# A change to a kernel

A Trainium2 kernel in Tile for eight cores. Each change is traced through the code before it is run; then its result is given, and at the end why.

## The inputs

From the reference program:

~~~python
kernel_name = 'mk_conv_attn_hybrid_d2_conv_nhwc128_r2_4745e6'
~~~

The reference program's inputs, by name, type and shape, before any split over the cores:

~~~text
x: bfloat16 [8, 32, 32, 64]
L0_conv_kernel: bfloat16 [3, 3, 64, 64]
L0_conv_bias: bfloat16 [64]
L0_conv_offset_w: bfloat16 [3, 3, 64, 18]
L0_conv_offset_b: bfloat16 [18]
L1_attn_Wq: bfloat16 [64, 64]
L1_attn_bq: bfloat16 [64]
L1_attn_Wk: bfloat16 [64, 64]
L1_attn_bk: bfloat16 [64]
L1_attn_Wv: bfloat16 [64, 64]
L1_attn_bv: bfloat16 [64]
L1_ffn_gate_w: bfloat16 [32, 64]
L1_ffn_gate_b: bfloat16 [32]
L1_ffn_weight1: bfloat16 [32, 65, 256]
L1_ffn_weight2: bfloat16 [32, 257, 64]
~~~

## The kernel

This version passes the check below.

~~~python
import contextlib
import numpy as np
import ml_dtypes
from concourse import bass, mybir
from concourse.libnrt import PhysicalAddress
from concourse.replica_groups import get_dma_mask_from_physical, logical_to_physical_core_id
ACT = mybir.ActivationFunctionType
ALU = mybir.AluOpType
AX = mybir.AxisListType
BF = mybir.dt.bfloat16
F32 = mybir.dt.float32
I32 = mybir.dt.int32
NA, NX = 6, 19
NPIX = NA * NX
NR = NA + NX
G1 = 18 + 4 * NR
G0 = 5 * NR
GW = 248
NT = 8
def input_shard_spec():
    return {"x": (("core_a", "core_b", "hbm"), None, None, None)}
def _tap_row(k):
    return 18 + NR * (k - 5) if k >= 5 else NR * k
def _consts():
    bf = ml_dtypes.bfloat16
    p = np.arange(128)
    maskq = np.where(p[None, :] > p[:, None], -1e12, 0.0)
    same = (p[None, :] % 32 == p[:, None] % 32).astype(np.float32)
    masks = np.concatenate([maskq, maskq.T, same], axis=1).astype(np.float32).astype(bf)
    sel = np.zeros((128, 9, 128), np.float32)
    coord = np.zeros((128, GW + 1024), np.float32)
    for o in range(18):
        coord[32 + o, o] = 1.0
    for k in range(9):
        r0 = _tap_row(k)
        kx = k % 3
        col0 = r0 if k >= 5 else G1 + r0
        for a in range(NA):
            sel[r0 + a, k, a * NX:(a + 1) * NX] = 1.0
            coord[0, col0 + a] = 2 - a
            coord[1, col0 + a] = 1.0
            coord[32 + 2 * k, col0 + a] = 1.0
        for xi in range(NX):
            sel[r0 + NA + xi, k, xi:NPIX:NX] = 1.0
            coord[0, col0 + NA + xi] = kx - 1 - xi
            coord[2, col0 + NA + xi] = 1.0
            coord[32 + 2 * k + 1, col0 + NA + xi] = 1.0
    pos = np.arange(1024)
    h, w = pos // 32, pos % 32
    coord[0, GW:] = 1.0
    coord[1, GW:] = h % 2
    coord[2, GW:] = np.where(w < 16, w, w - 13)
    coord[32:50, GW:] = 1.0
    return masks, sel.reshape(128, -1).astype(bf), coord.astype(bf)
REACH = 2.0
def _general_consts():
    p = np.arange(128)
    pos = np.arange(1024)
    hw = np.stack([pos // 32, pos % 32]).astype(np.float32)
    pick = np.zeros((64, 18, 128), np.float32)
    for r in range(18):
        pick[r, r] = 1.0
        pick[32 + r % 2, r] = 1.0
    base = np.zeros((128, 9, 9), np.float32)
    for k in range(9):
        for t in range(8):
            base[:, k, t] = k // 3 - 1 - (4 * t + p // 32)
        base[:, k, 8] = k % 3 - 1 - p % 32
    return hw, pick.reshape(64, -1), base.reshape(128, -1)
def _general_deform(tc, nc, t1, x_tok, gp, rep, crd, ones, cbias, kernel):
    PE, DVE, SC, GP, SY = nc.tensor, nc.vector, nc.scalar, nc.gpsimd, nc.sync
    d_hw, d_pick, d_base = (nc.inline_tensor(c, name=n) for c, n in zip(_general_consts(), ("c_hw", "c_pick", "c_base")))
    kf = kernel.rearrange("y x c f -> (y x) c f")
    with tc.tile_pool(name="gsb", bufs=1) as gb, tc.tile_pool(name="gwk", bufs=2) as gw, tc.psum_pool(name="gps", bufs=1) as gs:
        offs = gb.tile([64, 1024], F32, name="g_offs")
        DVE.memset(offs[:], 0.0)
        SY.dma_start(out=offs[32:34, :], in_=d_hw[:, :])
        zero = gb.tile([128, 512], BF, name="g_zero")
        DVE.memset(zero[:], 0.0)
        gn = gb.tile([64, 32, 32], BF, name="g_gn")
        DVE.tensor_copy(gn[:], gp[0:64, 3:35, 1:33])
        gnf = gn[:].rearrange("c h w -> c (h w)")
        for hf in range(2):
            D = gs.tile([128, 512], F32, name="g_D", tag="d0", bufs=2)
            r0 = 3 + 16 * hf
            PE.matmul(D[:], lhsT=crd[:, 0:128], rhs=crd[:, GW + 512 * hf:GW + 512 * hf + 512], start=True, stop=False)
            for ch in range(6):
                ky, xo = ch % 3, (0 if ch < 3 else 2)
                PE.matmul(D[:], lhsT=rep[:, ch, 0:128], rhs=gp[:, r0 + ky - 1:r0 + ky + 15, xo:xo + 32], start=False, stop=(ch == 5))
            DVE.tensor_copy(offs[0:18, hf * 512:(hf + 1) * 512], D[0:18, :])
        acc = gs.tile([128, NT, 64], F32, name="g_acc", tag="a", bufs=1)
        PE.matmul(acc[:], lhsT=ones[:, 0:128], rhs=cbias[:].unsqueeze(1).to_broadcast([128, NT, 64]), start=True, stop=True)
        DVE.tensor_add(t1[:], acc[:], x_tok[:, :, 0, :])
        with tc.For_i(0, 9, 1) as k:
            pick = gb.tile([64, 2, 128], F32, name="g_pick")
            SY.dma_start(out=pick[:].rearrange("r a n -> r (a n)"), in_=d_pick[:, bass.ds(k * 256, 256)])
            base = gb.tile([128, 9], F32, name="g_base")
            SY.dma_start(out=base[:], in_=d_base[:, bass.ds(k * 9, 9)])
            wk = gb.tile([64, 64], BF, name="g_wk")
            SY.dma_start(out=wk[:].unsqueeze(1), in_=kf[bass.ds(k, 1)].rearrange("k c f -> c k f"))
            def hat(D, bias, name):
                h = gw.tile([128, 512], F32, name=name)
                SC.activation(h[:], D[:], ACT.Abs, bias=bias)
                DVE.tensor_scalar(h[:], h[:], 1.0, 1.0, op0=ALU.min, op1=ALU.subtract)
                return h
            yp = gs.tile([128, NT, 64], F32, name="g_yp", tag="y", bufs=1)
            for t in range(NT):
                PE.matmul(yp[:, t, :], lhsT=gnf[:, t * 128:(t + 1) * 128], rhs=wk[:], start=True, stop=True)
            Y = gb.tile([128, NT, 64], BF, name="g_Y")
            DVE.tensor_copy(Y[:], yp[:])
            ac = gs.tile([128, NT, 64], F32, name="g_ac", tag="a", bufs=1)
            PE.matmul(ac[:], lhsT=zero[:, 0:128], rhs=zero[:], start=True, stop=False)
            for hf in range(2):
                Dd = []
                for a in range(2):
                    D = gs.tile([128, 512], F32, name=f"g_D{a}", tag=f"d{a}", bufs=2)
                    PE.matmul(D[:], lhsT=pick[:, a, :], rhs=offs[:, hf * 512:(hf + 1) * 512], start=True, stop=True)
                    Dd.append(D)
                hx = hat(Dd[1], base[:, 8:9], "g_hx")
                for t in range(NT):
                    hy = hat(Dd[0], base[:, t:t + 1], "g_hy")
                    Sg = gw.tile([128, 512], BF, name="g_S")
                    DVE.tensor_mul(Sg[:], hy[:], hx[:])
                    for j in range(4):
                        PE.matmul(ac[:, 4 * hf + j, :], lhsT=Sg[:, j * 128:(j + 1) * 128], rhs=Y[:, t, :], start=False,
                                  stop=(hf == 1 and t == NT - 1 and j == 3))
            DVE.tensor_add(t1[:], t1[:], ac[:])
def kernel(tc, ins, outs):
    nc = tc.nc
    PE, DVE, SC, GP, SY = nc.tensor, nc.vector, nc.scalar, nc.gpsimd, nc.sync
    masks, sel, coord = _consts()
    d_mask = nc.inline_tensor(masks, name="c_mask")
    d_sel = nc.inline_tensor(sel, name="c_sel")
    d_coord = nc.inline_tensor(coord, name="c_coord")
    out = outs[0][:]
    ins = {k: v[:] for k, v in ins.items()}
    with tc.tile_pool(name="sb", bufs=1) as sb, tc.tile_pool(name="wk", bufs=3) as wk:
        SC.preload_act_table_set("natural_log_exp_and_others")
        x_tok = sb.tile([128, NT, 2, 64], BF, name="x_tok")
        xs = ins["x"].rearrange("b h w c -> (b h w) c").rearrange("(j p) c -> p j c", p=128)
        SY.dma_start(out=x_tok[:, 0:4, 0, :], in_=xs[:, 0:4])
        SC.dma_start(out=x_tok[:, 4:8, 0, :], in_=xs[:, 4:8])
        ow = sb.tile([128, 6, 18], BF, name="ow")
        off_w = ins["L0_conv_offset_w"]
        SY.dma_start(out=ow[0:64, 0:3, :], in_=off_w[:, 0].rearrange("y c o -> c y o"))
        SY.dma_start(out=ow[64:128, 0:3, :], in_=off_w[:, 1].rearrange("y c o -> c y o"))
        SY.dma_start(out=ow[0:64, 3:6, :], in_=off_w[:, 2].rearrange("y c o -> c y o"))
        ident = sb.tile([128, 128], BF, name="ident")
        GP.memset(ident[:], 1.0)
        GP.affine_select(ident[:], ident[:], pattern=[[-1, 128]], compare_op=ALU.is_equal, fill=0.0, base=0, channel_multiplier=1)
        ident = ident[:]
        obr = sb.tile([64, 1], BF, name="obr")
        GP.dma_start(out=obr[32:50, :], in_=ins["L0_conv_offset_b"].unsqueeze(1))
        crd = sb.tile([128, GW + 1024], BF, name="crd")
        GP.dma_start(out=crd[:], in_=d_coord[:, :])
        prt = sb.tile([64, 2, 32, 2], F32, name="prt")
        GP.memset(prt[:], 1.0 / 2048)
        GP.affine_select(prt[:], prt[:], pattern=[[0, 2], [-2, 32], [0, 2]], compare_op=ALU.is_ge, fill=0.0, base=0, channel_multiplier=1)
        GP.affine_select(prt[:], prt[:], pattern=[[0, 2], [2, 32], [0, 2]], compare_op=ALU.is_ge, fill=0.0, base=1, channel_multiplier=-1)
        selt = sb.tile([128, 9, 128], BF, name="selt")
        SY.dma_start(out=selt[:], in_=d_sel[:, :].rearrange("p (k n) -> p k n", k=9))
        ones = sb.tile([128, 512], BF, name="ones")
        DVE.memset(ones[:], 1.0)
        nones = sb.tile([128, 128], BF, name="nones")
        DVE.memset(nones[:], -1.0)
        eps = sb.tile([128, 1], F32, name="eps")
        DVE.memset(eps[:], 1e-5)
        rep = sb.tile([128, 6, GW], BF, name="rep")
        DVE.memset(rep[64:128, 3:6, :], 0.0)
        DVE.memset(rep[:, :, G1 + G0:], 0.0)
        gp = sb.tile([128, 38, 34], BF, name="gp")
        DVE.memset(gp[:], 0.0)
        w2 = sb.tile([128, 2, 3, 64], BF, name="w2")
        DVE.memset(w2[:], 0.0)
        cbias = sb.tile([128, 64], BF, name="cbias")
        DVE.memset(cbias[:], 0.0)
        wqkv = sb.tile([128, 3, 64], BF, name="wqkv")
        DVE.memset(wqkv[64:128], 0.0)
        gwT = sb.tile([128, 32], BF, name="gwT")
        DVE.memset(gwT[64:128], 0.0)
        ker = ins["L0_conv_kernel"]
        w01 = sb.tile([128, 3, 64], BF, name="w01")
        for hf in range(2):
            SY.dma_start(out=w01[64 * hf:64 * hf + 64], in_=ker[hf].rearrange("x c f -> c x f"))
            SY.dma_start(out=w2[64 * hf:64 * hf + 64, hf], in_=ker[2].rearrange("x c f -> c x f"))
        SY.dma_start(out=cbias[0:1, :], in_=ins["L0_conv_bias"].unsqueeze(0))
        cb = sb.tile([128, 384], BF, name="cb")
        SY.dma_start(out=cb[:], in_=d_mask[:, :])
        maskq, maskk, same = cb[:, 0:128], cb[:, 128:256], cb[:, 256:384]
        for n, (a, b) in enumerate((("L1_attn_Wq", "L1_attn_bq"), ("L1_attn_Wk", "L1_attn_bk"), ("L1_attn_Wv", "L1_attn_bv"))):
            SY.dma_start(out=wqkv[0:64, n, :], in_=ins[a])
            SY.dma_start(out=wqkv[64:65, n, :], in_=ins[b].unsqueeze(0))
        gw = sb.tile([32, 64], BF, name="gw")
        for t in range(2):
            SY.dma_start(out=gw[16 * t:16 * t + 16], in_=ins["L1_ffn_gate_w"][t::2])
        gbr = sb.tile([128, 32], BF, name="gbr")
        SY.dma_start(out=gbr[64:65, :], in_=ins["L1_ffn_gate_b"].unsqueeze(0))
        w1t = sb.tile([128, 16, 256], BF, name="w1t")
        for t in range(2):
            SY.dma_start(out=w1t[64 * t:64 * t + 64], in_=ins["L1_ffn_weight1"][t::2, 0:64].rearrange("e d h -> d e h"))
        b1 = sb.tile([32, 256], BF, name="b1")
        for t in range(2):
            SY.dma_start(out=b1[16 * t:16 * t + 16], in_=ins["L1_ffn_weight1"][t::2, 64, :])
        w2t = sb.tile([128, 2, 32, 64], BF, name="w2t")
        for ch in range(2):
            SY.dma_start(out=w2t[:, ch], in_=ins["L1_ffn_weight2"][:, ch * 128:(ch + 1) * 128, :].rearrange("e p o -> p e o"))
        b2 = sb.tile([32, 64], BF, name="b2")
        for t in range(2):
            SY.dma_start(out=b2[16 * t:16 * t + 16], in_=ins["L1_ffn_weight2"][t::2, 256, :])
        def replicate(eng, dst, src):
            P = src.shape[0]
            eng.tensor_copy(dst[:, :, 0:18], src)
            for c0, k0, nk in ((18, 5, 4), (G1, 0, 5)):
                v = dst[:, :, c0:c0 + nk * NR].rearrange("p n (k r) -> p n k r", k=nk)
                s = src[:, :, 2 * k0:2 * (k0 + nk)].rearrange("p n (k t) -> p n k t", t=2)
                eng.tensor_copy(v[:, :, :, 0:NA], s[:, :, :, 0:1].to_broadcast([P, 3, nk, NA]))
                eng.tensor_copy(v[:, :, :, NA:NR], s[:, :, :, 1:2].to_broadcast([P, 3, nk, NX]))
        replicate(GP, rep[:, 0:3], ow[:, 0:3])
        replicate(DVE, rep[0:64, 3:6], ow[0:64, 3:6])
        obf = sb.tile([64, 1], F32, name="obf")
        GP.tensor_copy(obf[32:50], obr[32:50])
        crm = GP.tensor_scalar(crd[32:50, 0:GW], crd[32:50, 0:GW], obf[32:50], None, op0=ALU.mult)
        ev = [sb.tile([128, 7, 256], BF, name=f"ev{h}") for h in range(2)]
        nT = sb.tile([128, 1024], BF, name="nT")
        n2T = sb.tile([128, 1024], BF, name="n2T")
        with tc.issue_after(crm.ins):
            for z in (nT, n2T):
                GP.memset(z[64:128, :], 0.0)
                GP.memset(z[64:65, :], 1.0)
        S = sb.tile([NPIX, 9, 1024], BF, name="S")
        win = sb.tile([128, 66, 64], BF, name="win")
        lnh = [sb.tile([128, 1024], BF, name=f"lnh{g}") for g in range(2)]
        gh = sb.tile([128, 39 * NX], BF, name="gh")
        GP.memset(gh[:, 38 * NX:], 0.0)
        t1 = sb.tile([128, NT, 64], F32, name="t1")
        far = sb.tile([18, 1024], BF, name="far")
        farb = sb.tile([128, 1], BF, name="farb")
        fari = sb.tile([1, 1], I32, name="fari")
        vaug = sb.tile([128, NT, 65], BF, name="vaug")
        t2 = sb.tile([128, NT, 64], BF, name="t2")
        t2T = sb.tile([64, 1024], BF, name="t2T")
        n1 = sb.tile([128, NT, 64], BF, name="n1")
        n2 = sb.tile([128, NT, 64], BF, name="n2")
        uT = sb.tile([128, 1024], BF, name="uT")
        Msb = sb.tile([128, 128], BF, name="Msb")
        wT = sb.tile([64, 2, 65], BF, name="wT")
        cand = sb.tile([32, 4, 8], F32, name="cand")
        samef = sb.tile([128, 128], F32, name="samef")
        onesf = sb.tile([128, 64], F32, name="onesf")
        pld = sb.tile([128, 32], BF, name="pld")
        eye2 = sb.tile([128, 64], BF, name="eye2")
        ot4 = sb.tile([128, 4, 32], BF, name="ot4")
        own = sb.tile([128, 2, 16], F32, name="own")
        Abig = sb.tile([128, 4, 256], BF, name="Abig")
        with tc.issue_after(crm.ins):
            GP.memset(vaug[:, :, 64:65], 1.0)
            GP.memset(Msb[:], 0.0)
            GP.tensor_copy(gwT[64:65, :].rearrange("p (t m) -> p t m", t=2), gbr[64:65, :].rearrange("p (m t) -> p t m", t=2))
            GP.tensor_copy(samef[:], same)
            GP.memset(onesf[:], 1.0)
            GP.memset(pld[:], 0.0)
            GP.tensor_copy(eye2[0:64], ident[0:64, 0:64])
            GP.tensor_copy(eye2[64:128], ident[64:128, 64:128])
            GP.memset(own[:], 0.0)
            for t in range(2):
                GP.memset(own[64 * t:64 * t + 64, t], 1.0)
            GP.memset(Abig[:], 0.0)
            for e in ev:
                GP.memset(e[:], 0.0)
        def rstd(dst, var):
            SC.activation(dst, var, ACT.Ln, bias=eps[:])
            SC.activation(dst, dst, ACT.Exp, scale=-0.5)
        mxs = sb.tile([128, NT, 2], F32, name="mxs")
        dms = sb.tile([128, NT, 128], BF, name="dms")
        def moments(hf):
            a = 4 * hf
            mvt = wk.tile([128, 4, 2], F32, name="lnmv")
            rs = wk.tile([128, 4], F32, name="lnrs")
            sts = [wk.tile([128, 6], F32, name="lnst", bufs=4) for i in range(4)]
            for i in range(5):
                if i < 4:
                    DVE.bn_stats(sts[i][:], t1[:, a + i])
                if i:
                    DVE.bn_aggr(mvt[:, i - 1], sts[i - 1][:])
            rstd(rs[:], mvt[:, :, 1])
            return mvt, rs
        def normed(hf, mvt, rs):
            a = 4 * hf
            if hf:
                nb = wk.tile([128, 4], F32, name="lnnb")
                DVE.scalar_tensor_tensor(nb[:], mvt[:, :, 0], -1.0, rs[:], op0=ALU.mult, op1=ALU.mult)
            for i in range(4):
                if i == 1 and hf:
                    SC.activation(n1[:, a + i], t1[:, a + i], ACT.Identity, bias=nb[:, i:i + 1], scale=rs[:, i:i + 1])
                else:
                    (GP if i == 3 else DVE).tensor_scalar(n1[:, a + i], t1[:, a + i], mvt[:, i, 0:1], rs[:, i:i + 1], op0=ALU.subtract, op1=ALU.mult)
        def flip(hf, bank):
            a = 4 * hf
            tp = bank([64, 512], BF, "tp")
            for i in range(4):
                PE.transpose(tp[:, i * 128:(i + 1) * 128], n1[:, a + i], ident)
            DVE.tensor_copy(nT[0:64, hf * 512:(hf + 1) * 512], tp[:])
        def queries(hf, bank):
            for n, c0 in enumerate((768, 512) if hf else (256, 0)):
                up = bank([128, 256], F32, "up")
                PE.matmul(up[:], lhsT=Msb[:], rhs=nT[:, c0:c0 + 256], start=True, stop=True)
                (SC.copy if hf or n else DVE.tensor_copy)(uT[:, c0:c0 + 256], up[:])
        def values(hf, bank):
            a, b = 4 * hf, 4 * hf + 4
            vp = bank([128, 4, 64], F32, "vp")
            for i in range(4):
                PE.matmul(vp[:, i, :], lhsT=nT[:, (a + i) * 128:(a + i + 1) * 128], rhs=wqkv[:, 2, :], start=True, stop=True)
            SC.copy(vaug[:, a:b, 0:64], vp[:])
        scs = {}
        def peak(q, bank, part=None):
            nk = q + 1
            if not part:
                scs[q] = bank([128, 1024], F32, "sc")
            sc = scs[q]
            for n, c in enumerate(range(0, nk, 4)):
                if part not in (None, n):
                    continue
                ce = min(c + 4, nk)
                PE.matmul(sc[:, c * 128:ce * 128], lhsT=uT[:, q * 128:(q + 1) * 128], rhs=nT[:, c * 128:ce * 128], start=True, stop=(q >= ce))
                if q < ce:
                    PE.matmul(sc[:, q * 128:ce * 128], lhsT=ident, rhs=maskq, start=False, stop=True)
            if part != 0:
                DVE.tensor_reduce(mxs[:, q, 0:1], sc[:, 0:nk * 128], axis=AX.X, op=ALU.max)
        def diag(q):
            SC.activation(dms[:, q], ident, ACT.Copy, scale=mxs[:, q, 0:1])
        def early(bank, mom):
            normed(0, *mom)
            flip(0, bank)
            queries(0, bank)
        with tc.psum_pool(name="psA", bufs=1) as ps:
            def bank(shape, dt, name, tag="v", bufs=2):
                return ps.tile(shape, dt, name=name, tag=tag, bufs=bufs)
            def warm(n, src):
                wm = bank([128, 512], F32, "wm", "c", 1)
                for _ in range(n):
                    PE.matmul(wm[:], lhsT=ones[:, 0:128], rhs=src, start=True, stop=True)
            warm(6, ones[:])
            xsq = sb.tile([128, NT, 64], BF, name="xsq")
            for hf in range(2):
                a, b = 4 * hf, 4 * hf + 4
                SC.activation(xsq[:, a:b], x_tok[:, a:b, 0, :], ACT.Square)
                DVE.tensor_copy(x_tok[:, a:b, 1, :], x_tok[:, a:b, 0, :])
            xTa = bank([128, 12, 32], BF, "xTa", "x", 1)
            xTb = bank([128, 20, 32], BF, "xTb", "d", 2)
            sums = bank([64, 2], F32, "sums")
            for j in range(NT):
                PE.matmul(sums[:, 0:1], lhsT=x_tok[:, j, 0, :], rhs=ones[:, 0:1], start=(j == 0), stop=(j == NT - 1))
            for j in range(NT):
                sqm = PE.matmul(sums[:, 1:2], lhsT=xsq[:, j], rhs=ones[:, 0:1], start=(j == 0), stop=(j == NT - 1))
            mv = sb.tile([64, 2], F32, name="mv")
            DVE.tensor_copy(mv[:], sums[:])
            gst = bank([128, 2], F32, "gst")
            gmm = PE.matmul(gst[:], lhsT=prt[:].rearrange("p a b c -> p (a b c)"), rhs=mv[:], start=True, stop=True)
            with tc.issue_after(sqm.ins):
                warm(2, ones[:])
            for j in range(NT):
                PE.transpose(xTa[:, 4 * j:4 * j + 4] if j < 3 else xTb[:, 4 * j - 12:4 * j - 8], x_tok[:, j].rearrange("p a c -> p (a c)"), ident)
            gm = sb.tile([128, 4], F32, name="gm")
            DVE.tensor_copy(gm[:, 0:1], gst[:, 0:1])
            DVE.scalar_tensor_tensor(gm[:, 1:2], gm[:, 0:1], gm[:, 0:1], gst[:, 1:2], op0=ALU.mult, op1=ALU.subtract)
            SC.activation(gm[:, 2:3], gm[:, 1:2], ACT.Ln, bias=eps[:], scale=-1.0)
            SC.activation(gm[:, 2:3], gm[:, 2:3], ACT.Exp, scale=-0.5)
            DVE.scalar_tensor_tensor(gm[:, 3:4], gm[:, 0:1], -1.0, gm[:, 2:3], op0=ALU.mult, op1=ALU.mult)
            with tc.issue_after(gmm.ins):
                warm(7, ones[:])
            for p0, xo in ((0, 1), (64, 0)):
                pr = slice(p0, p0 + 64)
                SC.activation(gp[pr, 3:15, xo:xo + 32], xTa[pr], ACT.Identity, bias=gm[pr, 3:4], scale=gm[pr, 2:3])
                DVE.tensor_scalar(gp[pr, 15:35, xo:xo + 32], xTb[pr], gm[pr, 0:1], gm[pr, 2:3], op0=ALU.subtract, op1=ALU.mult)
            def offsets(hf):
                cs = slice(hf * 512, (hf + 1) * 512)
                for g, c0 in enumerate((G1, 0)):
                    D = bank([128, 512], F32, "D", "d", 2)
                    r0 = 3 + 16 * hf
                    PE.matmul(D[:], lhsT=crd[:, c0:c0 + 128], rhs=crd[:, GW + 512 * hf:GW + 512 * hf + 512], start=True, stop=False)
                    for ch in range(6):
                        ky = ch % 3
                        xo = 0 if ch < 3 else 2
                        PE.matmul(D[:], lhsT=rep[:, ch, c0:c0 + 128],
                                  rhs=gp[:, r0 + ky - 1:r0 + ky + 15, xo:xo + 32], start=False, stop=(ch == 5))
                    mn = wk.tile([128, 512], F32, name="mn")
                    dc = wk.tile([128, 512], F32, name="dc")
                    DVE.tensor_scalar(dc[:].bitcast(I32), D[:].bitcast(I32), 0x7FFFFFFF, None, op0=ALU.bitwise_and)
                    DVE.tensor_scalar(mn[:], dc[:], 1.0 - 2.0 ** -24, None, op0=ALU.min)
                    SC.activation(lnh[g][:, cs], mn[:], ACT.Ln, bias=1.0, scale=-1.0)
                    if g == 1:
                        GP.tensor_scalar(far[:, cs], dc[0:18, :], REACH, None, op0=ALU.is_gt)
            def windows(q0, q1):
                for q in range(q0, q1):
                    n = min(8, 33 - q * 8)
                    wp = bank([128, 8, 128], BF, "wp", "x", 1)
                    for i in range(n):
                        r = q * 8 + i
                        PE.transpose(wp[:, i, :], gh[:, r * NX:r * NX + 128], ident)
                    DVE.tensor_copy(win[:, q * 16:q * 16 + 2 * n, :].rearrange("p a b -> p (a b)"), wp[:, 0:n, :].rearrange("p a b -> p (a b)"))
            val01 = sb.tile([128, NT, 3, 128], BF, name="val01")
            val2 = sb.tile([128, 4, 3, 128], BF, name="val2")
            Sv = S[:].rearrange("q k (h w) -> q k h w", h=32)
            def sampling(hf, ks=range(9)):
                cs = slice(hf * 512, (hf + 1) * 512)
                for k in ks:
                    L = bank([128, 512], F32, "L", "l", 2)
                    PE.matmul(L[:], lhsT=selt[:, k, :], rhs=lnh[k // 5][:, cs], start=True, stop=True)
                    SC.activation(S[:, k, cs], L[0:NPIX, :], ACT.Exp)
            def gather_conv(hf):
                cps = bank([128, 4, 64], F32, "cps", "c", 1)
                PE.matmul(cps[:], lhsT=ones[:, 0:128], rhs=cbias[:].unsqueeze(1).to_broadcast([128, 4, 64]), start=True, stop=False)
                def sample(dst, po, t, ky):
                    dv = dst[po:po + 64].rearrange("c x (b w) -> c x b w", b=4)
                    for ii in range(2):
                        i = 2 * t + ii
                        for j in range(2):
                            PE.matmul(dv[:, :, 2 * ii:2 * ii + 2, 16 * j:16 * j + 16], lhsT=win[0:NPIX, (2 * i + ky) * 2 + j, :],
                                      rhs=Sv[:, 3 * ky:3 * ky + 3, 2 * i:2 * i + 2, 16 * j:16 * j + 16], start=True, stop=True)
                for t in range(4 * hf, 4 * hf + 4):
                    v01 = bank([128, 3, 128], F32, "v01")
                    for ky in range(2):
                        sample(v01, 64 * ky, t, ky)
                    (SC.copy if hf and t % 2 else DVE.tensor_copy)(val01[:, t], v01[:])
                    for kx in range(3):
                        PE.matmul(cps[:, t - 4 * hf, :], lhsT=val01[:, t, kx, :], rhs=w01[:, kx, :], start=False, stop=False)
                for s in (2 * hf, 2 * hf + 1):
                    v2 = bank([128, 3, 128], F32, "v2", "d", 2)
                    for t in (2 * s, 2 * s + 1):
                        sample(v2, 64 * (t % 2), t, 2)
                    (SC.copy if hf else DVE.tensor_copy)(val2[:, s], v2[:])
                    for t in (2 * s, 2 * s + 1):
                        for kx in range(3):
                            PE.matmul(cps[:, t - 4 * hf, :], lhsT=val2[:, s, kx, :], rhs=w2[:, t % 2, kx, :], start=False, stop=(kx == 2 and t % 4 == 3))
                a, b = 4 * hf, 4 * hf + 4
                DVE.tensor_add(t1[:, a:b], cps[:], x_tok[:, a:b, 0, :])
            gh3 = gh[:, 0:38 * NX].rearrange("p (h w) -> p h w", w=NX)
            offsets(0)
            DVE.tensor_copy(gh3[0:64], gp[0:64, :, 1:1 + NX])
            DVE.tensor_copy(gh3[64:128], gp[64:128, :, 13:13 + NX])
            windows(0, 5)
            sampling(0)
            offsets(1)
            gather_conv(0)
            xbank = lambda shape, dt, name: bank(shape, dt, name, "x", 1)
            for n in range(2):
                wtp = xbank([64, 65], BF, "wtp")
                PE.transpose(wtp[:], wqkv[0:65, n, :], ident[0:65, 0:65])
                DVE.tensor_copy(wT[:, n, :], wtp[:])
            gtp = xbank([64, 32], BF, "gtp")
            PE.transpose(gtp[:], gw[:], ident[0:32, 0:32])
            DVE.tensor_copy(gwT[0:64, :], gtp[:])
            mps = xbank([65, 65], F32, "mps")
            PE.matmul(mps[:], lhsT=wT[:, 0, :], rhs=wT[:, 1, :], start=True, stop=True)
            DVE.tensor_scalar_mul(Msb[0:65, 0:65], mps[:], 0.125)
            sampling(1, range(7))
            with tc.high_priority():
                mom = moments(0)
            sampling(1, (7, 8))
            nfar = bank([128, 2], F32, "nfar", "c", 1)
            for j in range(NT):
                PE.matmul(nfar[:, 0:1], lhsT=far[:, j * 128:(j + 1) * 128], rhs=ones[0:18, 0:1], start=(j == 0), stop=(j == NT - 1))
            DVE.tensor_copy(farb[:], nfar[:, 0:1])
            PE.matmul(nfar[0:1, 1:2], lhsT=farb[:], rhs=ones[:, 0:1], start=True, stop=True)
            DVE.tensor_scalar_min(fari[:], nfar[0:1, 1:2], 1.0)
            flag = nc.values_load(fari[:], min_val=0, max_val=1)
            with tc.high_priority():
                early(lambda shape, dt, name: bank(shape, dt, name, "l", 2), mom)
            gather_conv(1)
        with tc.If(flag > 0):
            _general_deform(tc, nc, t1, x_tok, gp, rep, crd, ones, cbias, ker)
            with tc.psum_pool(name="gps2", bufs=1) as ps2:
                early(lambda shape, dt, name: ps2.tile(shape, dt, name=name, tag="g", bufs=2), moments(0))
        with tc.psum_pool(name="psB", bufs=1) as ps:
            def mbank(shape, dt, name):
                return ps.tile(shape, dt, name=name, tag="m", bufs=2)
            def sbank(shape, dt, name):
                return ps.tile(shape, dt, name=name, tag="s", bufs=2)
            pTs = {}
            tf = sb.tile([128, NT, 64], F32, name="tf")
            mv2 = sb.tile([128, NT, 2], F32, name="mv2")
            rs2 = sb.tile([128, NT], F32, name="rs2")
            def weigh(q, part=None):
                nk = q + 1
                if not part:
                    pTs[q] = wk.tile([128, NT, 128], BF, name="pT", bufs=8)
                pT = pTs[q]
                for c in range(0, nk, 4):
                    if part not in (None, c // 4):
                        continue
                    ce = min(c + 4, nk)
                    st = ps.tile([128, 4, 128], F32, name="st", tag="t", bufs=2)
                    PE.matmul(st[:, 0:ce - c, :], lhsT=nones[:], rhs=dms[:, q].unsqueeze(1).to_broadcast([128, ce - c, 128]), start=True, stop=False)
                    for kt in range(c, ce):
                        PE.matmul(st[:, kt - c, :], lhsT=nT[:, kt * 128:(kt + 1) * 128], rhs=uT[:, q * 128:(q + 1) * 128], start=False, stop=(kt != q and kt == ce - 1))
                        if kt == q:
                            PE.matmul(st[:, kt - c, :], lhsT=ident, rhs=maskk, start=False, stop=True)
                    SC.activation(pT[:, c:ce, :], st[:, 0:ce - c, :], ACT.Exp)
            def weigh_whole(q):
                nk = q + 1
                pTs[q] = pT = wk.tile([128, NT, 128], BF, name="pT", bufs=8)
                st = sbank([128, NT, 128], F32, "stw")
                for c in range(0, nk, 4):
                    ce = min(c + 4, nk)
                    PE.matmul(st[:, c:ce, :], lhsT=nones[:], rhs=dms[:, q].unsqueeze(1).to_broadcast([128, ce - c, 128]), start=True, stop=False)
                    for kt in range(c, ce):
                        PE.matmul(st[:, kt, :], lhsT=nT[:, kt * 128:(kt + 1) * 128], rhs=uT[:, q * 128:(q + 1) * 128], start=False, stop=(kt != q and kt == ce - 1))
                        if kt == q:
                            PE.matmul(st[:, kt, :], lhsT=ident, rhs=maskk, start=False, stop=True)
                SC.activation(pT[:, 0:nk, :], st[:, 0:nk, :], ACT.Exp)
            os = {}
            def attend(a, m=2, tiles=None):
                if a not in os:
                    os[a] = mbank([128, m, 65], F32, "o")
                o = os[a]
                for q in tiles or range(a + m - 1, a - 1, -1):
                    for kt in range(q + 1):
                        PE.matmul(o[:, q - a, :], lhsT=pTs[q][:, kt, :], rhs=vaug[:, kt, :], start=(kt == 0), stop=(kt == q))
            def settle(a, m=2):
                o = os[a]
                rc = wk.tile([128, m], F32, name=f"rc{m}")
                sts = [wk.tile([128, 6], F32, name="lnst2", bufs=8) for _ in range(m)]
                DVE.reciprocal(rc[:], o[:, :, 64])
                for i in range(m - 1, -1, -1):
                    DVE.scalar_tensor_tensor(tf[:, a + i], o[:, i, 0:64], rc[:, i:i + 1], t1[:, a + i], op0=ALU.mult, op1=ALU.add)
                for i in range(m - 1, -1, -1):
                    DVE.bn_stats(sts[i][:], tf[:, a + i])
                for i in range(m - 1, -1, -1):
                    DVE.bn_aggr(mv2[:, a + i], sts[i][:])
            def spin(n, w=512, tag="t", bufs=2):
                wm = ps.tile([128, 512], F32, name="wm", tag=tag, bufs=bufs)
                for _ in range(n):
                    PE.matmul(wm[:, 0:w], lhsT=ones[:, 0:128], rhs=ones[:, 0:w], start=True, stop=True)
            def scale(a, eng, tiles=(0, 1)):
                for q in (a + i for i in tiles):
                    eng.tensor_scalar(n2[:, q], tf[:, q], mv2[:, q, 0:1], rs2[:, q:q + 1], op0=ALU.subtract, op1=ALU.mult)
            def spread(a, m=2):
                rstd(rs2[:, a:a + m], mv2[:, a:a + m, 1])
            def turn(a):
                c = a // 2
                tp = ps.tile([64, 256], BF, name="tp2", tag="t", bufs=2)
                for i in range(2):
                    PE.transpose(tp[:, i * 128:(i + 1) * 128], n2[:, a + i], ident)
                SC.copy(n2T[0:64, c * 256:(c + 1) * 256], tp[:])
            def route(a):
                c = a // 2
                PE.matmul(LG[32 * c:32 * c + 32, :], lhsT=gwT[:], rhs=n2T[:, c * 256:(c + 1) * 256], start=True, stop=True)
            def best(c):
                DVE.max(cand[:, c], LG[32 * c:32 * c + 32, :])
            with tc.manual_schedule(engines={mybir.EngineType.PE, mybir.EngineType.DVE, mybir.EngineType.Activation, mybir.EngineType.Pool}):
                mvt, rs = moments(1)
                peak(3, sbank)
                normed(1, mvt, rs)
                diag(3)
                values(0, mbank)
                peak(2, sbank)
                spin(3)
                flip(1, mbank)
                weigh(3)
                diag(2)
                peak(1, sbank)
                queries(1, mbank)
                peak(0, sbank)
                peak(7, sbank)
                diag(1)
                diag(0)
                values(1, mbank)
                weigh(2)
                peak(6, sbank)
                diag(7)
                weigh(1)
                weigh(0)
                peak(5, sbank)
                diag(6)
                weigh(7, 0)
                weigh(7, 1)
                peak(4, sbank)
                diag(5)
                weigh(6, 0)
                diag(4)
                attend(0, 4)
                settle(0, 4)
                weigh(6, 1)
                weigh_whole(5)
                attend(6, 2, (7,))
                weigh_whole(4)
                attend(6, 2, (6,))
                settle(6)
                spread(0, 4)
                GP.tensor_copy(t2[:, 0:4], tf[:, 0:4])
                scale(2, GP)
                scale(0, GP, (0,))
                spin(1)
                attend(4)
                t2p = [mbank([64, 512], BF, "t2p")]
                for q in range(4):
                    PE.transpose(t2p[0][:, q * 128:(q + 1) * 128], t2[:, q], ident)
                spin(2)
                spread(6)
                SC.copy(t2T[:, 0:512], t2p[0][:])
                settle(4)
                GP.tensor_copy(t2[:, 4:8], tf[:, 4:8])
                scale(6, DVE)
                scale(0, DVE, (1,))
                spread(4)
                turn(2)
                turn(6)
                LG = ps.tile([128, 256], F32, name="LG", tag="s", bufs=2)
                turn(0)
                route(2)
                scale(4, DVE)
                route(6)
                turn(4)
                route(0)
                route(4)
                t2p.append(mbank([64, 512], BF, "t2p"))
                for q in range(4):
                    PE.transpose(t2p[1][:, q * 128:(q + 1) * 128], t2[:, 4 + q], ident)
                fin = sb.tile([128, NT, 64], BF, name="fin")
                top = sb.tile([128, 8], F32, name="top")
                DVE.max(top[:], LG[:])
                for c in range(4):
                    DVE.tensor_copy(cand[:, c], top[32 * c:32 * c + 32])
                lgs = sb.tile([128, 256], F32, name="lgs")
                SC.copy(lgs[:], LG[:])
                SC.copy(t2T[:, 512:1024], t2p[1][:])
                yps = [ps.tile([128, 4, 64], F32, name=f"yp{h}", tag="t", bufs=2) for h in range(2)]
                t2v = t2T[:].rearrange("c (p j) -> c j p", j=8)
                zz = sbank([128, 64], F32, "zz")
                zr, zps = zz[0:64, 0:32], zz[:, 32:33]
                hps = mbank([128, 2, 32], F32, "hps")
                for ch in range(2):
                    PE.matmul(hps[:, ch], lhsT=b1[:, ch * 128:(ch + 1) * 128], rhs=ident[0:32, 0:32], start=(ch == 0), stop=False)
                for j in range(NT):
                    PE.matmul(yps[j // 4][:, j % 4, :], lhsT=t2v[:, j], rhs=ident[0:64, 0:64], start=(j % 4 == 0), stop=False)
                cf = cand[:].rearrange("p c k -> p (c k)")
                m8 = sb.tile([32, 8], F32, name="m8")
                DVE.max(m8[:], cf)
                nmx = sb.tile([128, 1], F32, name="nmx")
                for c in range(4):
                    if c % 2:
                        GP.tensor_scalar(nmx[32 * c:32 * c + 32], m8[:, 0:1], -1.0, None, op0=ALU.mult)
                    else:
                        SC.mul(nmx[32 * c:32 * c + 32], m8[:, 0:1], -1.0)
                rc8 = sb.tile([32, 32], F32, name="rc8")
                DVE.match_replace(rc8[:], m8[:], cf, -3e38)
                s128 = sb.tile([128, 8], F32, name="s128")
                for c in range(4):
                    DVE.scalar_tensor_tensor(s128[32 * c:32 * c + 32], rc8[:, 8 * c:8 * c + 8], 2e38, cand[:, c], op0=ALU.add, op1=ALU.max)
                E = sb.tile([128, 256], F32, name="E")
                Z = sb.tile([128, 1], F32, name="Z")
                SC.activation(E[:], lgs[:], ACT.Exp, bias=nmx[:], accum_out=Z[:])
                R = sb.tile([128, 256], F32, name="R")
                DVE.match_replace(R[:], s128[:], lgs[:], -3e38)
                A = sb.tile([128, 256], BF, name="A")
                DVE.scalar_tensor_tensor(A[:], R[:], -2e38, E[:], op0=ALU.is_lt, op1=ALU.mult)
                Zd = sb.tile([128, 32], F32, name="Zd")
                GP.tensor_scalar(Zd[:], samef[:, 0:32], Z[:], None, op0=ALU.mult)
                At = sb.tile([128, 2, 4, 32], BF, name="At")
                PE.matmul(zps, lhsT=samef[:], rhs=Z[:], start=True, stop=True)
                atp = sbank([128, 2, 1024], BF, "atp")
                for i in range(2):
                    PE.transpose(atp[:, i, 0:128], A[:, i * 128:(i + 1) * 128], ident)
                PE.matmul(zr, lhsT=onesf[:], rhs=Zd[:], start=True, stop=True)
                DVE.tensor_copy(At[:].rearrange("p i c e -> p i (c e)"), atp[:, :, 0:128])
                rzr = sb.tile([64, 32], F32, name="rzr")
                DVE.reciprocal(rzr[:], zr)
                rZ = sb.tile([128, 1], F32, name="rZ")
                DVE.reciprocal(rZ[:], zps)
                for c in range(4):
                    GP.tensor_copy(Abig[32 * c:32 * c + 32, c], A[32 * c:32 * c + 32])
                pp = mbank([64, 32], F32, "pp")
                for n, j in enumerate((0, 2, 4, 6, 1, 3, 5, 7)):
                    PE.matmul(pp[:], lhsT=n2[:, j], rhs=At[:, j % 2, j // 2, :], start=(n == 0), stop=(n == NT - 1))
                for t in range(2):
                    DVE.tensor_mul(pld[64 * t:64 * t + 64, 16 * t:16 * t + 16], pp[:, 16 * t:16 * t + 16], rzr[:, 16 * t:16 * t + 16])
                for ch in range(2):
                    for m in range(16):
                        PE.matmul(hps[:, ch, m::16], lhsT=w1t[:, m, ch * 128:(ch + 1) * 128], rhs=pld[:, m::16], start=False, stop=(ch == 1 and m == 15))
                hm = sb.tile([128, 2, 32], BF, name="hm")
                SC.activation(hm[:], hps[:], ACT.Gelu)
                op = sbank([128, 64], F32, "op")
                PE.matmul(op[:], lhsT=same[0:32, :], rhs=b2[:], start=True, stop=False)
                opt = sbank([128, 16, 2], F32, "opt")
                for m in range(16):
                    for ch in range(2):
                        PE.matmul(opt[:, m, :], lhsT=w2t[:, ch, 2 * m:2 * m + 2, :].rearrange("p e f -> p (e f)"), rhs=hm[:, ch, m::16], start=(ch == 0), stop=(ch == 1))
                DVE.tensor_mul(ot4[:].rearrange("p c (t m) -> p c t m", t=2), opt[:].rearrange("p m t -> p t m").unsqueeze(1).to_broadcast([128, 4, 2, 16]),
                               own[:].unsqueeze(1).to_broadcast([128, 4, 2, 16]))
                PE.matmul(op[:], lhsT=ot4[:].rearrange("p c e -> p (c e)"), rhs=eye2[:], start=False, stop=True)
                oe = sb.tile([128, 64], BF, name="oe")
                DVE.tensor_scalar_mul(oe[:], op[:], rZ[:])
                for j in range(NT):
                    PE.matmul(yps[j // 4][:, j % 4, :], lhsT=Abig[:].rearrange("e c (p j) -> e j (c p)", j=8)[:, j], rhs=oe[:], start=False, stop=(j % 4 == 3))
                DVE.tensor_copy(fin[:, 0:4], yps[0][:])
                SC.copy(fin[:, 4:8], yps[1][:])
        of = out.rearrange("b h w c -> b (h w c)").rearrange("b (p f) -> p b f", p=128)
        SY.dma_start(out=of[:, 0, :], in_=fin[:].rearrange("p j c -> p (j c)"))
        with tc.collective(replica_groups=[list(range(8))], shared_outs=[e[:] for e in ev], sems=4) as cc:
            for arm in tc.SwitchCoreId([mybir.EngineType.Pool]):
                first = arm.logical - arm.logical % 8
                cores = [logical_to_physical_core_id(first + r, arm.node_id_4) for r in range(8)]
                me = arm.logical % 8
                root = PhysicalAddress.from_phys(cores[0], node_id=arm.node_id_4)
                mask = [get_dma_mask_from_physical(c, cores[0]) for c in cores]
                if not me:
                    cc.wait_entry_barrier(synchronizes=[e[:] for e in ev])
                for h in range(2):
                    if me:
                        cc.remote_dma(ev[h][:, me - 1, :], fin[:, 4 * h:4 * h + 4].rearrange("p j c -> p (j c)"), remote_sem=cc.sems[2 * h + (me > 3)],
                                      pid=root.pnc, routing_id=root.rid, dma_engine_mask=mask[me])
                    else:
                        for g, (a, b) in enumerate(((1, 4), (4, 8))):
                            cc.wait_inc(cc.sems[2 * h + g], sum(bin(m).count("1") for m in mask[a:b]), acquire=[ev[h][:, a - 1:b - 1]])
            for h in range(2):
                for g, (a, b) in enumerate(((1, 4), (4, 8))):
                    (SY, SC)[g].dma_start(out=of[:, a:b, h * 256:(h + 1) * 256], in_=ev[h][:, a - 1:b - 1])
~~~

## The check

Each version is built for the chip and then run in the instruction-level simulator with its race detector on. The run must end, and the outputs must be finite and agree with the reference within bounds. A version can fail by a data race, a semaphore race, a deadlock, NaN or inf, wrong values, a read of memory that it has not written, or a refusal by the build. The simulator fills memory that was never written with NaN and refuses most reads of bytes that still belong to an earlier tile. Tile gives a tile its slot at its first write; tiles of one tag take their slots in the order in which the code first writes them, while other ready work may be reordered; a deadlock over slots is found when the kernel is built. The race detector takes semaphore waits and drains, with what follows from them, as order. Queue order serves between TensorE's matmuls and transposes, except in the row-tile case below; on another engine it does not order a compute instruction's write after an earlier compute instruction's read, whatever the distance. It also counts as data races, when nothing orders them, two engines on one PSUM bank and 32-partition quadrant, reads included; two matmuls from different row tiles of one tiling mode into one bank and quadrant; and two Pool instructions in which different Q7 cores both read or both write the same 16 partitions, the cores being counted from each operand's start partition. A wait on an engine's compute instruction covers its earlier compute instructions. Most reads of SBUF or PSUM bytes last written under another tensor's name are refused, padding included.

## Change 1, to the kernel above

~~~diff
--- before.py
+++ after.py
@@ -161,8 +161,6 @@
         SY.dma_start(out=selt[:], in_=d_sel[:, :].rearrange("p (k n) -> p k n", k=9))
         ones = sb.tile([128, 512], BF, name="ones")
         DVE.memset(ones[:], 1.0)
-        nones = sb.tile([128, 128], BF, name="nones")
-        DVE.memset(nones[:], -1.0)
         eps = sb.tile([128, 1], F32, name="eps")
         DVE.memset(eps[:], 1e-5)
         rep = sb.tile([128, 6, GW], BF, name="rep")
@@ -227,6 +225,7 @@
             for z in (nT, n2T):
                 GP.memset(z[64:128, :], 0.0)
                 GP.memset(z[64:65, :], 1.0)
+            GP.memset(nT[96:97, :], 1.0)
         S = sb.tile([NPIX, 9, 1024], BF, name="S")
         win = sb.tile([128, 66, 64], BF, name="win")
         lnh = [sb.tile([128, 1024], BF, name=f"lnh{g}") for g in range(2)]
@@ -270,8 +269,7 @@
         def rstd(dst, var):
             SC.activation(dst, var, ACT.Ln, bias=eps[:])
             SC.activation(dst, dst, ACT.Exp, scale=-0.5)
-        mxs = sb.tile([128, NT, 2], F32, name="mxs")
-        dms = sb.tile([128, NT, 128], BF, name="dms")
+        mxs = sb.tile([128, NT, 2], BF, name="mxs")
         def moments(hf):
             a = 4 * hf
             mvt = wk.tile([128, 4, 2], F32, name="lnmv")
@@ -326,8 +324,10 @@
                     PE.matmul(sc[:, q * 128:ce * 128], lhsT=ident, rhs=maskq, start=False, stop=True)
             if part != 0:
                 DVE.tensor_reduce(mxs[:, q, 0:1], sc[:, 0:nk * 128], axis=AX.X, op=ALU.max)
-        def diag(q):
-            SC.activation(dms[:, q], ident, ACT.Copy, scale=mxs[:, q, 0:1])
+        def row(q):
+            r = scs[q][0:1, 0:128]
+            PE.matmul(r, lhsT=mxs[:, q, 0:1], rhs=ident, start=True, stop=True)
+            SC.mul(uT[96:97, q * 128:(q + 1) * 128], r, -1.0)
         def early(bank, mom):
             normed(0, *mom)
             flip(0, bank)
@@ -490,9 +490,8 @@
                         continue
                     ce = min(c + 4, nk)
                     st = ps.tile([128, 4, 128], F32, name="st", tag="t", bufs=2)
-                    PE.matmul(st[:, 0:ce - c, :], lhsT=nones[:], rhs=dms[:, q].unsqueeze(1).to_broadcast([128, ce - c, 128]), start=True, stop=False)
                     for kt in range(c, ce):
-                        PE.matmul(st[:, kt - c, :], lhsT=nT[:, kt * 128:(kt + 1) * 128], rhs=uT[:, q * 128:(q + 1) * 128], start=False, stop=(kt != q and kt == ce - 1))
+                        PE.matmul(st[:, kt - c, :], lhsT=nT[:, kt * 128:(kt + 1) * 128], rhs=uT[:, q * 128:(q + 1) * 128], start=(kt == c), stop=(kt != q and kt == ce - 1))
                         if kt == q:
                             PE.matmul(st[:, kt - c, :], lhsT=ident, rhs=maskk, start=False, stop=True)
                     SC.activation(pT[:, c:ce, :], st[:, 0:ce - c, :], ACT.Exp)
@@ -502,9 +501,8 @@
                 st = sbank([128, NT, 128], F32, "stw")
                 for c in range(0, nk, 4):
                     ce = min(c + 4, nk)
-                    PE.matmul(st[:, c:ce, :], lhsT=nones[:], rhs=dms[:, q].unsqueeze(1).to_broadcast([128, ce - c, 128]), start=True, stop=False)
                     for kt in range(c, ce):
-                        PE.matmul(st[:, kt, :], lhsT=nT[:, kt * 128:(kt + 1) * 128], rhs=uT[:, q * 128:(q + 1) * 128], start=False, stop=(kt != q and kt == ce - 1))
+                        PE.matmul(st[:, kt, :], lhsT=nT[:, kt * 128:(kt + 1) * 128], rhs=uT[:, q * 128:(q + 1) * 128], start=(kt == c), stop=(kt != q and kt == ce - 1))
                         if kt == q:
                             PE.matmul(st[:, kt, :], lhsT=ident, rhs=maskk, start=False, stop=True)
                 SC.activation(pT[:, 0:nk, :], st[:, 0:nk, :], ACT.Exp)
@@ -551,37 +549,36 @@
                 mvt, rs = moments(1)
                 peak(3, sbank)
                 normed(1, mvt, rs)
-                diag(3)
+                row(3)
                 values(0, mbank)
                 peak(2, sbank)
                 spin(3)
                 flip(1, mbank)
-                weigh(3)
-                diag(2)
+                row(2)
                 peak(1, sbank)
                 queries(1, mbank)
+                weigh(3)
                 peak(0, sbank)
+                row(1)
                 peak(7, sbank)
-                diag(1)
-                diag(0)
+                row(0)
+                weigh(2)
                 values(1, mbank)
-                weigh(2)
                 peak(6, sbank)
-                diag(7)
                 weigh(1)
                 weigh(0)
+                row(7)
                 peak(5, sbank)
-                diag(6)
                 weigh(7, 0)
+                row(6)
                 weigh(7, 1)
                 peak(4, sbank)
-                diag(5)
-                weigh(6, 0)
-                diag(4)
+                row(5)
                 attend(0, 4)
                 settle(0, 4)
-                weigh(6, 1)
+                weigh(6)
                 weigh_whole(5)
+                row(4)
                 attend(6, 2, (7,))
                 weigh_whole(4)
                 attend(6, 2, (6,))
~~~

### Trace

1. The diff, in order.
 - `nones` [128,128] BF and its DVE memset go.
 - `GP.memset(nT[96:97, :], 1.0)` is added inside the `tc.issue_after(crm.ins)` block.
 - `mxs` becomes BF and `dms` goes.
 - `diag(q)` (ScalarE) becomes `row(q)`: a PE matmul into `scs[q][0:1, 0:128]` (PSUM tag "s"), then a `SC.mul` into `uT[96:97, q*128:(q+1)*128]`.
 - `weigh` and `weigh_whole` lose the `nones`×`dms` matmul; the first key matmul of each chunk takes `start=(kt == c)`.
 - The manual schedule has eight `row` calls in place of eight `diag` calls. Some `weigh` calls move, and `weigh(6, 0)`/`weigh(6, 1)` become `weigh(6)`.

2. Leftover names. `nones` was read only by the two removed matmuls; `spin` and `warm` use `ones`. `dms` was written in `diag` and read in those same two lines. The deleted calls are diag 3, 2, 1, 0, 7, 6, 5, 4, and the new ones are row 3, 2, 1, 0, 7, 6, 5, 4. No dangling name remains, and SBUF use falls.

3. The new Pool memset. `GP.memset(z[64:128, :], 0.0)` starts at partition 64, so by the check's counting partitions 96–111 belong to its third core. The new memset starts at 96, so its first core writes them. Does anything order the two? They overlap in bytes of the one tile `nT`, so this is a write-after-write dependence that Tile tracks through the tile's access history, and Tile owns all semaphores. The Trainium skill's GPSIMD page says that consecutive Pool instructions are no barrier between cores, so a semaphore wait is what must serve here. `GP.memset(own[:], 0.0)` followed by `GP.memset(own[64:128, 1], 1.0)` has the same core mismatch on overlapping bytes and goes through the same mechanism. The tracked dependence closes it. One partition at start 96 is an ordinary operand.

4. Does a 1 in row 96 of `nT` disturb other readers?
 - `queries`: `lhsT=Msb[:]`, with Msb zeroed and filled only at `[0:65, 0:65]`. Row 96 of Msb is 0, so nothing is added.
 - `values`: `rhs=wqkv[:, 2, :]`; `DVE.memset(wqkv[64:128], 0.0)`, then only row 64 is filled. Row 96 is 0.
 - `peak(q)`: contributes nT[96]·uT[96]. Columns 65–127 of Msb are 0, so `up` row 96 is 0, and `uT[:, c0:c0 + 256]` copies all 128 rows. uT[96] is therefore written, and is 0, until `row(q)`.
 - `flip` writes only `nT[0:64]`, so row 96 survives.

5. Does each `row(q)` come after both its `queries` and its `peak(q)`? `queries(0)` fills columns 0–511 in `early`, before psB, and again in the If branch when that is taken. `queries(1)` fills 512–1023 and stands after `peak(1)` and before `peak(0)`. Rows 3, 2, 1, 0 use columns below 512, and rows 7, 6, 5, 4 come after `queries(1)`. `peak(q)` alone reads column block q of uT before `row(q)`. Later peaks read their own blocks, whose row 96 is still 0. No copy overwrites a finished row.

6. Operands of `row`. `mxs[:, q, 0:1]` is [128,1] BF at byte 4q; `ident` is [128,128] BF; the output is [1,128] F32 in one bank, so K=128, M=1, N=128. The `nfar[0:1, 1:2]` matmul has M=1 also. All 128 rows of the array are used, so there is no row-tile pair. `SC.mul` reads PSUM partition 0 and writes BF to SBUF partition 96. A move between quadrants is also made by `SC.mul(nmx[32 * c:32 * c + 32], m8[:, 0:1], -1.0)`. `tensor_reduce` with `ALU.max` now writes BF. A max only selects a value, so nothing is accumulated at low precision. Whether the builder's check looks only at sums is not shown; this stays a residual risk.

7. Hazards on `sc`. `row(q)` overwrites columns 0–127 of partition 0 while `sc` holds the scores. `tensor_reduce` reads `sc` and writes `mxs[:, q, 0:1]`, which the row matmul takes as lhsT. The matmul must therefore wait for the reduce, and nothing reads the scores later. The `SC.mul` reads `r` after a tracked matmul write. Its uT write follows `peak(q)`'s read through the reduce, and `weigh(q)` then has a tracked read. The bank is touched by PE, DVE, PE and ACT in a dependent chain, so there is no collision.

8. Slots of tag "s", two slots of two banks. `row` lengthens each sc tile's life, so could the build deadlock? The first-write order of the sc and stw tiles is sc3, sc2, sc1, sc0, sc7, sc6, sc5, sc4, stw5, stw4.
 - sc1 needs sc3 gone: row(3) precedes peak(1).
 - sc0 needs sc2 gone: row(2) precedes peak(1).
 - sc7 needs sc1 gone: row(1) stands directly before peak(7).
 - sc6 needs sc0 gone: row(0) precedes peak(6).
 - sc5 needs sc7 gone: row(7) precedes peak(5).
 - sc4 needs sc6 gone: row(6) precedes peak(4).
 - stw5 needs sc5 gone: row(5) precedes weigh_whole(5).
 - stw4 needs stw5 or sc4 gone: stw5's Exp and row(4) both precede weigh_whole(4).
 
 Every release lies earlier in the written order, so no cycle forms. In tag "t", each `st` is consumed at once by its Exp. In tag "m", the order of `vp`, `tp`, `up` and `o` never needs a tile whose last reader comes later: `attend(6)` holds one slot until `settle(6)`, and the next "m" tile is `attend(4)`'s `o`. Eight pT tiles fit `bufs=8`. `weigh(6)` with `part=None` allocates once and runs c=0 and c=4.

9. Each `weigh` after its `row`: row 3 then weigh(3); row 2 then weigh(2); rows 1 and 0 then weigh(1) and weigh(0); row 7 then weigh(7, 0); row 6 then weigh(6); row 5 then weigh_whole(5); row 4 then weigh_whole(4). All hold.

10. Accumulation flags. `st` is [128,4,128] F32, which is 2048 bytes, one bank. For q=7, c=4: kt=4 has start=True and clears the bits of the whole bank; kt=5, 6, 7 have start=False onto clear bits in disjoint columns, so they overwrite; then `maskk` adds onto kt=7, whose bits are set. This is the first idiom on the Trainium skill's PSUM page for groups sharing a bank: `first_mm` only on the first, with disjoint columns. For q=0, kt=0 starts and the mask accumulates. For `weigh_whole(4)`, c=0 clears bank 0 with kt 0–3, and c=4 clears bank 1 with kt=4 followed by the mask. For `weigh_whole(5)`, c=4 covers kt=4 (start), kt=5 and the mask. Every column the Exp reads was written.

11. Values. The matmul adds nT[96]·uT[96] = 1·(−bf16(max_q)) for every key column, in query column q, which is where the removed term put it. Before, `dms` rounded the F32 max to BF when the diagonal was written. Now the reduce's output rounds it, and transposition through `ident` and the −1.0 multiply are exact. The exponent is unchanged apart from summation order, so there is no overflow and no new error.

12. No fault is established. The riskiest new access is the row matmul over partition 0 of a score tile: the reduce's result as its own lhsT orders it after the read, and the row's position before the slot's next user closes the slot question. What stays open is the builder's view of a BF max-reduce and the single-partition Pool memset at 96. The forecast is a pass.

Verdict before the run: it passes the check (chance of passing: 83 in 100).

### Result

The version passed the check.

## Why change 1 passed

A near version deadlocked:

~~~text
concourse.bass_interp.DeadlockException: Deadlock detected!
Tile sc_1046 (needed by I-1047, InstMatmult from kernel.py::322) is waiting for a slot of tag 's' of pool 'psB' (bufs=2); all of that tag's slots are held by sc_1024, sc_1042.
If the tiles on a line above must be live at the same time, raise bufs= for their tag or give some of them another tag.
Core 0, ins I-1048, InstMatmult from kernel.py::322 deadlocked waiting for instruction I-1047, InstMatmult from kernel.py::322 to start in instruction I-1048
Core 0, ins I-1049, InstMatmult from kernel.py::324 deadlocked waiting for instruction I-1048, InstMatmult from kernel.py::322 to start in instruction I-1049
[cut]
~~~

From that version to this one:

~~~diff
--- before.py
+++ after.py
@@ -560,6 +560,6 @@
                 weigh(3)
                 peak(0, sbank)
+                row(1)
                 peak(7, sbank)
-                row(1)
                 row(0)
                 weigh(2)
~~~

Tag `"s"` of `psB` has two slots, and each `sc` tile now lives until its `row(q)`, which writes and reads `scs[q][0:1, 0:128]`. First writes run sc3, sc2, sc1, sc0, sc7, sc6, sc5, sc4, so sc7 takes the slot of sc1. The line that keeps this right is `row(1)` printed directly before `peak(7, sbank)`: sc1's last accesses then stand ahead of the matmul that needs its slot.

The near version had `peak(7, sbank)` before `row(1)`. PE is in the `tc.manual_schedule` set, so its order is the written one. The first `peak(7)` matmul waits for a slot held by sc1 and sc0, while the matmul of `row(1)` that would let sc1 go stands behind it on PE.

The message fits. It names tag `'s'`, `bufs=2` and the two tiles that hold the slots, and the waiting I-1047, I-1048 and I-1049 match `peak(7)`: two chunk matmuls, then the mask matmul. The holders `sc_1024` and `sc_1042` are sc1 and sc0 by the written order, in which `row(3)` and `row(2)` already stand before `peak(1, sbank)`; the message itself gives no tile index.

The deciding rule comes from the code and the message: no use of a tile may stand, on an ordered engine, behind the first write of the tile taking its slot or behind anything that waits for that write. The near version gave no program, so nothing reached a chip.

The trace in hindsight. The forecast was right. Step 8 decided it: it lists the eight slot handovers of tag `"s"` among the `sc` and `stw` tiles, including "sc1 needs sc3 gone" and "row(1) stands directly before peak(7)", the handover that the near version breaks. Recounting the eight handovers, byte 4q, the eight `pT` tiles and the bank flags against the code agrees. 

The pass settles the doubt of steps 6 and 12 on the BF max-reduce and the one-partition memset at 96, for the builder and simulator. Step 3 rested on Tile's tracking of overlapping Pool writes; the simulator's pass shows no race there but says nothing of the chip.

To carry over. When a change adds a later use of a PSUM tile inside a manual schedule, list the tag's tiles in first-write order and check that each tile's uses stand, on every ordered engine, before the first write of the tile that takes its slot and before whatever waits for that write.
